# A change to a kernel

A Trainium2 kernel in raw Bass. Each change is traced through the code before it is run; then its result is given, and at the end why.

## The inputs

From the reference program:

~~~python
kernel_name = 'mk_adaln_d1_jaxref_r4_bde05e'
_drawn_inputs = setup_inputs
def setup_inputs(seed: int=0):
    np.random.seed(seed)
    _w = jnp.asarray
    def _L0_attn_setup():
        import jax, jax.numpy as jnp
        import numpy as np
        ROPE_THETA = 10000.0
        def _apply_rope(x, theta=ROPE_THETA):
            L, d_k = (x.shape[-2], x.shape[-1])
            inv_freq = 1.0 / theta ** (jnp.arange(0, d_k, 2, dtype=jnp.float32) / d_k)
            ang = jnp.arange(L, dtype=jnp.float32)[:, None] * inv_freq[None, :]
            ang = jnp.repeat(ang, 2, axis=-1)
            xr = x.reshape(x.shape[:-1] + (d_k // 2, 2))
            rot = jnp.stack((-xr[..., 1], xr[..., 0]), axis=-1).reshape(x.shape)
            return x * jnp.cos(ang) + rot * jnp.sin(ang)
        key = jax.random.key(seed)
        k1, k2, k3 = jax.random.split(key, 3)
        B, L, D = (2, 512, 512)
        std_qkv = np.sqrt(2.0 / (D + 3 * D)).astype(np.float32)
        std_o = np.sqrt(2.0 / (D + D)).astype(np.float32)
        return {'x': jax.random.normal(k1, (B, L, D), dtype=jnp.float32), 'W_qkv': jax.random.normal(k2, (3 * D, D), dtype=jnp.float32) * std_qkv, 'W_o': jax.random.normal(k3, (D, D), dtype=jnp.float32) * std_o}
    _L0_attn_in = _L0_attn_setup()
    def _L0_ffn_setup():
        import jax, jax.numpy as jnp
        import numpy as np
        TOP_K = 2
        key = jax.random.key(seed)
        k0, k1, k2, k3 = jax.random.split(key, 4)
        B, S, D, E, H = (4, 256, 512, 16, 256)
        x = jax.random.normal(k0, (B, S, D), jnp.float32) * 0.02
        Wg = jax.random.normal(k1, (E, D), jnp.float32) * 0.02
        balance_bias = jnp.zeros((E,), jnp.float32)
        W1 = jax.random.normal(k2, (E, D, H), jnp.float32) * 0.02
        W2 = jax.random.normal(k3, (E, H, D), jnp.float32) * 0.02
        return {'x': x, 'Wg': Wg, 'balance_bias': balance_bias, 'W1': W1, 'W2': W2}
    _L0_ffn_in = _L0_ffn_setup()
    _L0_c = _w((lambda *s: np.random.randn(*s).astype(np.float32) * 0.05)(4, 512))
    _L0_wmod = _w((lambda *s: np.random.randn(*s).astype(np.float32) * 0.05)(512, 6 * 512) * 512 ** (-0.5))
    _d = {'L0_attn_x': _L0_attn_in['x'], 'L0_attn_W_qkv': _L0_attn_in['W_qkv'], 'L0_attn_W_o': _L0_attn_in['W_o'], 'L0_ffn_Wg': _L0_ffn_in['Wg'], 'L0_ffn_balance_bias': _L0_ffn_in['balance_bias'], 'L0_ffn_W1': _L0_ffn_in['W1'], 'L0_ffn_W2': _L0_ffn_in['W2'], 'L0_c': _L0_c, 'L0_wmod': _L0_wmod}
    _x0 = _d['L0_attn_x']
    _d['L0_attn_x'] = jax.random.normal(jax.random.fold_in(jax.random.key(seed), 1), (4, 1024, 512), dtype=_x0.dtype)
    del _x0
    return _d
def setup_inputs(seed=0):
    import zlib
    import numpy as np
    out = dict(_drawn_inputs(seed))
    spreads = {'L0_ffn_balance_bias': (0.0, 0.8)}
    factors = {'L0_attn_W_qkv': 3.076,
     'L0_attn_W_o': 2.773,
     'L0_ffn_Wg': 4.448,
     'L0_ffn_W1': 4.239,
     'L0_ffn_W2': 4.152}
    for name, (base, spread) in spreads.items():
        noise = np.random.default_rng([zlib.crc32(name.encode()), seed]).standard_normal(out[name].shape)
        drawn = base * np.exp(spread * noise) if base else spread * noise
        out[name] = jnp.asarray(drawn.astype(out[name].dtype))
    for name, factor in factors.items():
        out[name] = (out[name] * factor).astype(out[name].dtype)
    return out
~~~

## The kernel

This version passes the check below. Parts that the changes do not touch are left out, as marked.

~~~python
import concourse.bass as bass
from concourse import mybir
from contextlib import ExitStack
B, L, D, H = 4, 1024, 512, 16
DH = D // H
E, F = 16, 256
P = 128
NT = L // P
TT = B * NT
C = D // P
HG = 4
G = H // HG
QC = 512
NQC = L // QC
EPS = 1e-5
SCALE = 1.0 / float(DH) ** 0.5
MROW = 3 * DH
# ... lines 18 to 33 stand in the diff
assert len(PAIRS) == STEPS and NM == 2 * STEPS
PROJECT = {project_step(i, t): (i, t) for i in range(GROUPS) for t in range(NT)}
TURN = {step + 2: it for step, it in PROJECT.items()}
# ... lines 37 to 53 stand in the diff
LOAD_MOD2 = {STEPS * (G * b + G - 1): b for b in range(B)}
LOAD_RES = {step - 2: bt for step, bt in SECOND.items()}
# ... lines 56 to 59 left out
    if step in SCORE:
        uses.append(("max", NM * SCORE[step][0] + SCORE[step][1]))
    for kind, table in (("norm", NORM_C), ("turn", TURN), ("max_turn", MAX_TURN), ("out", SECOND),
                        ("second_t", SECOND_T), ("logits", SECOND_L)):
        if step in table:
            major, minor = table[step]
            uses.append((kind, (2 if kind == "max_turn" else NT) * major + minor))
    if step in SCORE:
        uses.append(("max", NM * SCORE[step][0] + SCORE[step][1] + 1))
    if step in PROJECT:
        uses.append(("project", NT * PROJECT[step][0] + PROJECT[step][1]))
    return uses
RING = [use for step in TIMELINE for use in uses_of(step)]
PLACE = {use: k for k, use in enumerate(RING)}
BANK = {use: k % BANKS for k, use in enumerate(RING)}
# ... lines 75 to 77 left out
def adaln_block(nc, x, w_qkv_t, w_o_t, wg_t, bal, w1, w2, c_t, w_mod, ident, masks, rope, k_ones,
# ... lines 79 to 81 left out
    ALU, ACT, AX = mybir.AluOpType, mybir.ActivationFunctionType, mybir.AxisListType
# ... lines 83 to 89 left out
    with ctx:
        def sem(name):
            return ctx.enter_context(nc.semaphore(name))
# ... lines 93 to 96 left out
        def keep(name, shape, dt=f32):
            return ctx.enter_context(nc.sbuf_tensor(name, shape, dt))
        ident_f = keep("ident_f", [P, P])
        logits = keep("logits", [P, TT, E])
        with ExitStack() as part:
            def sb(name, shape, dt=f32):
                return part.enter_context(nc.sbuf_tensor(name, shape, dt))
            w_parts = sb("w_parts", [P, 2, 2, C, 384], f32r)
# ... lines 105 to 121 stand in the diff
            x_res = sb("x_res", [P, D])
            x_hat = sb("x_hat", [P, D])
# ... lines 124 to 130 stand in the diff
            mean_var = sb("mean_var", [P, 2, 2])
            rstd = sb("rstd", [P, 2, 2])
# ... lines 133 to 140 stand in the diff
            c_exp = sb("c_exp", [P, C, B])
# ... lines 142 to 157 stand in the diff
            raw_mod_in = [sem("raw_mod_in0"), sem("raw_mod_in1")]
            const_ready, w_lo_out, w_hi_out = sem("const_ready"), sem("w_lo_out"), sem("w_hi_out")
            silu_step, mod_ps, mod_step, mod_ready, mod_out = (
                sem("silu_step"), sem("mod_ps"), sem("mod_step"), sem("mod_ready"), sem("mod_out"))
            with nc.Block() as block:
# ... lines 163 to 169 stand in the diff
                    for k in range(6):
                        if k >= 2:
                            sp.wait_ge(mod_ps, k - 1)
                        sp.dma_start(raw_mod[k % 2], w_mod[:, :, k, :]).then_inc(raw_mod_in[k % 2], 16)
                    for k in range(6):
                        sp.wait_ge(mod_ready, k + 1)
                        sp.dma_start(mod_dram[k, :, :], mod_row[k]).then_inc(mod_out, 16)
# ... lines 177 to 183 stand in the diff
                            pool.wait_ge(w_split, 1)
                        pool.dma_start(raw_w, w_qkv_t[:, 2 * half:2 * half + 2, :]).then_inc(raw_w_in, 16)
                        pool.wait_ge(w_split_hi, half + 1)
                        nc.gpsimd.tensor_tensor(w_lo_stage[half], raw_w,
                                                w_hi_stage[:, 2 * half:2 * half + 2, :].bitcast(f32),
# ... lines 189 to 194 stand in the diff
                        act.wait_ge(raw_w_in, 16 * (half + 1))
                        nc.scalar.copy(w_hi_stage[:, 2 * half:2 * half + 2, :], raw_w).then_inc(w_split_hi, 1)
                    act.wait_ge(w_split, 2)
                    for half in range(2):
# ... lines 199 to 247 left out
                def _(pe):
                    pe.wait_ge(silu_step, 4)
                    for k in range(6):
# ... lines 251 to 253 left out
                        for c in range(C):
                            mm = nc.tensor.matmul(ring[0:B, k % 2, :], c_den[:, c, :], raw_mod[k % 2][:, c, :],
                                                  start=(c == 0), stop=(c == C - 1))
                        mm.then_inc(mod_ps, 1)
            mod1_in, mod2_in = sem("mod1_in"), sem("mod2_in")
            w_parts_in = [sem("w_parts_in0"), sem("w_parts_in1")]
            x_in_s = [sem("x_in0"), sem("x_in1")]
            stat_step, rstd_step, rstd_ready = sem("stat_step"), sem("rstd_step"), sem("rstd_ready")
            stat_ready, x_hat_ready, h_ready = sem("stat_ready"), sem("x_hat_ready"), sem("h_ready")
# ... lines 263 to 273 stand in the diff
            x_hat2, h2_ready = sem("x_hat2"), sem("h2_ready")
# ... lines 275 to 281 stand in the diff
                    def load_w(i):
                        if i == 0:
                            sp.wait_ge(w_lo_out, 16 * 2 * G)
                            sp.wait_ge(w_hi_out, 16 * G)
# ... lines 286 to 301 left out
                    def load_mod2(b):
                        if b:
                            sp.wait_ge(h2_ready, b * NT)
                        for k in (GA, SB, CB):
                            sp.dma_start(mod_b[:, k, :], mod_dram[k, b:b + 1, :].to_broadcast([P, D]))\
                                .then_inc(mod2_in, 16)
                    def load_residual(b, t):
                        u = b * NT + t
# ... lines 310 to 326 stand in the diff
                        if i >= 2:
                            sp.wait_ge(st_ps, STEPS * (i - 1))
                        sp.dma_start(stack_t[MROW:MROW + 2 * HG, i % 2, 0, :, half * QC:half * QC + QC].bitcast(f32),
                                     max_row[MROW:MROW + 2 * HG, :].bitcast(f32).unsqueeze(1).to_broadcast([2 * HG, HG, QC]))\
                            .then_inc(max_in, 16)
                    for step in TIMELINE:
# ... lines 333 to 337 left out
                            load_x(*LOAD_X[step])
                        if step in LOAD_W:
# ... lines 340 to 347 stand in the diff
                            b, t = SECOND_STAT[step]
                            sp.wait_ge(x1_ready, b * NT + t + 1)
# ... lines 350 to 357 left out
                def _(pe):
                    def bank_free(use):
# ... lines 360 to 362 left out
                        kind, u = RING[k]
# ... lines 364 to 402 left out
                    def turn(i, t):
# ... lines 404 to 406 left out
                        for s in range(2):
                            mm = nc.tensor.transpose(ring[:, BANK[use], s * P:s * P + P],
                                                     rope_a[:, t % 2, s * P:s * P + P], ident_f[:, :])
                        mm.then_inc(turn_ps, 1)
                    def score_rows(i, m):
                        h, qt, kc = MAXES[m]
                        use = ("max", NM * i + m)
                        width = min((qt + 1) * P - kc * 512, 512)
# ... lines 415 to 419 left out
                        mm = nc.tensor.matmul(ring[:, BANK[use], 0:width],
# ... lines 421 to 423 left out
                        if diagonal:
                            mm = nc.tensor.matmul(ring[:, BANK[use], width - P:width], ident_b[:, :],
                                                  masks_b[:, 0, :], start=False, stop=True)
# ... lines 427 to 433 stand in the diff
                                                     max_tok[:, t, :], ident_f[:, :])
# ... lines 435 to 441 stand in the diff
                            pe.wait_ge(max_in, 16 * (2 * i + qc + 1))
                        if step >= 2:
                            pe.wait_ge(exp_ready, step - 1)
                        for j in range(2):
                            h = 2 * hp + j
                            mm = nc.tensor.matmul(pair[:, step % 2, j, q0:QC],
# ... lines 448 to 450 left out
                            if diagonal:
                                mm = nc.tensor.matmul(pair[:, step % 2, j, q0:q0 + P], ident_b[:, :],
                                                      masks_b[:, 1, :], start=False, stop=True)
# ... lines 454 to 475 stand in the diff
                        pe.wait_ge(y_ready, 2 * (G * b + G - 1) + t // (NT // 2) + 1)
                        bank_free(use)
                        for g in range(G):
                            mm = nc.tensor.matmul(ring[:, BANK[use], :], y_t[:, g, t * P:t * P + P], w_out[:, g, :],
                                                  start=(g == 0), stop=(g == G - 1))
                        mm.then_inc(o_ps, 1)
                    def second_turn(b, t):
# ... lines 483 to 485 left out
                        for c in range(C):
                            mm = nc.tensor.transpose(ring[:, BANK[use], c * P:c * P + P],
                                                     h2[:, c * P:c * P + P], ident_f[:, :])
                        mm.then_inc(h2t_ps, 1)
                    def gate_logits(b, t):
# ... lines 491 to 493 left out
                        for c in range(C):
                            mm = nc.tensor.matmul(ring[:, BANK[use], 0:E], h2_t[:, c, :], w_gate[:, c, :],
                                                  start=(c == 0), stop=(c == C - 1))
                        mm.then_inc(logit_ps, 1)
                    for step in TIMELINE:
# ... lines 499 to 506 left out
                        if step in MAX_TURN:
                            turn_max(*MAX_TURN[step])
                        if step in SECOND:
                            out_projection(*SECOND[step])
                        if step in SECOND_T:
# ... lines 512 to 518 stand in the diff
                        if step in PROJECT:
                            project(*PROJECT[step])
# ... lines 521 to 533 stand in the diff
                        if b:
                            act.wait_ge(qkv_ps, NT * (G * b - 1) + t + 1)
                        nc.scalar.copy(h_hi[:, :, t * P:t * P + P],
                                       ring[:, BANK[use], :].rearrange("p (c n) -> p c n", c=C)).then_inc(ht_hi, 1)
                    def values_of(i, t):
# ... lines 539 to 555 stand in the diff
                        act.wait_ge(max_ps, 2 * i + half + 1)
                        if i or half:
# ... lines 558 to 574 stand in the diff
                        if b or t:
                            act.wait_ge(logit_ps, b * NT + t)
                        nc.scalar.copy(h2_t[:, :, :].rearrange("p c n -> p (c n)"), ring[:, BANK[use], :])\
                            .then_inc(h2t_ready, 1)
                    def take_logits(b, t):
                        use = ("logits", b * NT + t)
                        act.wait_ge(logit_ps, b * NT + t + 1)
                        nc.scalar.copy(logits[:, b * NT + t, :], ring[:, BANK[use], 0:E]).then_inc(logit_ready, 1)
                    act.wait_ge(w_lo_out, 16 * 2 * G)
# ... lines 584 to 589 stand in the diff
                            high_parts(*TURN[step])
                        if step in MAX_TURN:
                            rows_of_max(*MAX_TURN[step])
                        if step in SECOND_T:
                            second_turned(*SECOND_T[step])
                        if step in SECOND_L:
# ... lines 596 to 601 stand in the diff
                def _(dve):
                    def maximum(i, m):
# ... lines 604 to 630 stand in the diff
                            dve.wait_ge(rstd_ready, u - 1)
# ... lines 632 to 651 left out
                    def low_norm(b, t):
                        u = b * NT + t
                        use = ("norm", u)
                        cols = slice(t * P, t * P + P)
                        dve.wait_ge(ht_hi, u + 1)
                        nc.vector.tensor_tensor(h_lo[:, :, cols], ring[:, BANK[use], :].rearrange("p (c n) -> p c n", c=C),
# ... lines 658 to 669 stand in the diff
                        use = ("project", u)
                        dve.wait_ge(v_ready, u + 1)
                        if u >= 2:
# ... lines 673 to 695 stand in the diff
                        if t == 0:
# ... lines 697 to 711 left out
                    def second_normalise(b, t):
# ... lines 713 to 722 left out
                        nc.vector.scalar_tensor_tensor(out=h2[:, :], in0=h2[:, :],
                                                       scalar=rstd2[:, u % 2, 1:2], in1=mod_b[:, SB, :],
                                                       op0=ALU.mult, op1=ALU.add).then_inc(h2_ready, 1)
# ... lines 726 to 733 stand in the diff
                            normalise(*NORM_B[step])
                        if step in SECOND_STAT:
# ... lines 736 to 743 stand in the diff
                            low_parts(*TURN[step])
                        if step in SECOND:
                            gate_output(*SECOND[step])
                        if step in SCORE:
# ... lines 748 to 788 left out
        with ExitStack() as part:
            def sb(name, shape, dt=f32):
                return part.enter_context(nc.sbuf_tensor(name, shape, dt))
# ... lines 792 to 806 left out
            with ExitStack() as inner:
                def tmp(name, shape, dt=f32):
                    return inner.enter_context(nc.sbuf_tensor(name, shape, dt))
# ... lines 810 to 828 left out
                tiles = tmp("tiles", [P, E])
# ... lines 830 to 840 left out
                tok_ps = inner.enter_context(nc.psum_tensor("tok_ps", [P, SLOTS], f32))
# ... lines 842 to 972 left out
            with ExitStack() as inner:
                def ips(name, shape):
                    return inner.enter_context(nc.psum_tensor(name, shape, f32))
# ... lines 976 to 1153 left out
def _constants(np):
    ident = np.eye(P, dtype=np.float32)
    later = np.triu(np.ones((P, P), np.float32), 1) * np.float32(-1e30)
    masks = np.ascontiguousarray(np.stack([later, later.T], 1))
    inv = np.float32(1.0) / np.float32(10000.0) ** (np.arange(0, DH, 2, dtype=np.float32) / np.float32(DH))
# ... lines 1159 to 1165 stand in the diff
    rows = lambda n: np.ascontiguousarray(np.broadcast_to(np.arange(n, dtype=np.float32), (P, n)))
    tok_ids = np.ascontiguousarray(np.arange(TT * P, dtype=np.float32).reshape(TT, P).T)
    earlier = np.triu(np.ones((P, P), np.float32), 1)
    return dict(ident=ident, masks=masks, rope=rope, k_ones=k_ones, counts=rows(P),
# ... lines 1170 to 1195 left out
~~~

## The check

Each version is built for the chip and then run in the instruction-level simulator with its race detector on. The run must end, and the outputs must be finite and agree with the reference within bounds. A version can fail by a data race, a semaphore race, a deadlock, NaN or inf, wrong values, a read of memory that it has not written, or a refusal by the build. The simulator fills memory that was never written with NaN and refuses most reads of bytes that still belong to an earlier tile.

## Change 1, to the kernel above

~~~diff
--- before.py
+++ after.py
@@ -18,16 +18,17 @@
 STEPS = 24
 GROUPS = B * G
 BANKS = 3
+PROBS = 3
 PRIMED = 1
 def project_step(i, t):
-    return STEPS * (i - 1) + 3 * t - 7
+    return STEPS * (i - 1) + 3 * t - 13
 def norm_step(b, t):
     return project_step(G * b, t) - 4
 def second_step(b, t):
     last = STEPS * (G * b + G - 1)
     return last + 12 + 3 * t if t < NT // 2 else last + STEPS + 3 + 3 * (t - NT // 2)
-PAIRS = [(qc, hp, kt) for qc in range(NQC) for hp in range(2) for kt in range(4 * (qc + 1))]
-BLOCK_END = {n: 2 * qc + hp for n, (qc, hp, kt) in enumerate(PAIRS) if kt == 4 * qc + 3}
+PAIRS = [(qc, kt, hp) for qc in range(NQC) for kt in range(4 * (qc + 1)) for hp in range(2)]
+CHUNK_END = {n: qc for n, (qc, kt, hp) in enumerate(PAIRS) if kt == 4 * qc + 3 and hp}
 MAXES = [(h, qt, kc) for qt in range(NT) for h in range(HG) for kc in range(qt // 4 + 1)]
 NM = len(MAXES)
 HALF_MAXES = [sum(qt < 4 for h, qt, kc in MAXES), NM]
@@ -37,17 +38,20 @@
 NORM_A = {norm_step(b, t): (b, t) for b in range(B) for t in range(NT)}
 NORM_B = {step + 1: bt for step, bt in NORM_A.items()}
 NORM_C = {step + 2: bt for step, bt in NORM_A.items()}
-MAX_FROM = {i: STEPS * (i - 1) + 4 for i in range(GROUPS)}
+MAX_FROM = {i: STEPS * (i - 1) + 1 for i in range(GROUPS)}
 SCORE = {MAX_FROM[i] + m // 2: (i, m - m % 2) for i in range(GROUPS) for m in range(NM)}
 MAX_COMBINE = {MAX_FROM[i] + HALF_MAXES[half] // 2: (i, half) for i in range(GROUPS) for half in range(2)}
-MAX_TURN = {step + 1: ih for step, ih in MAX_COMBINE.items()}
-TAKE = {STEPS * i + n + 1: (i, k) for i in range(GROUPS) for n, k in BLOCK_END.items()}
-SCALE_Y = {step + 1: (i, k // 2) for step, (i, k) in TAKE.items() if k % 2}
+MAX_SUM = {step + 1: ih for step, ih in MAX_COMBINE.items()}
+MAX_PARTS = {step + 2: ih for step, ih in MAX_COMBINE.items()}
+MAX_TURN = {step + 3: ih for step, ih in MAX_COMBINE.items()}
+TAKE = {STEPS * i + n + 1: (i, qc) for i in range(GROUPS) for n, qc in CHUNK_END.items()}
 SECOND = {second_step(b, t): (b, t) for b in range(B) for t in range(NT)}
 SECOND_STAT = {step + 1: bt for step, bt in SECOND.items()}
 SECOND_H = {step + 2: bt for step, bt in SECOND.items()}
 SECOND_T = {step + 3: bt for step, bt in SECOND.items()}
 SECOND_L = {step + 4: bt for step, bt in SECOND.items()}
+STACK_OUT = {step: (i, t // 2) for step, (i, t) in TURN.items() if t % 2}
+STACK_IN = {step + 1: ij for step, ij in STACK_OUT.items()}
 LOAD_X = {step - 2: bt for step, bt in NORM_A.items()}
 LOAD_W = {project_step(i, 0) - (10 if i else 5): i for i in range(GROUPS)}
 LOAD_MOD1 = {norm_step(b, 0) - 4: b for b in range(B)}
@@ -105,17 +109,16 @@
             h_hi = sb("h_hi", [P, C, L], f32r)
             h_lo = sb("h_lo", [P, C, L], f32r)
             stack_t = sb("stack_t", [P, 2, 2, HG, L], f32r)
-            parts = sb("parts", [P, 2, 4, 2 * P], f32r)
+            parts = sb("parts", [P, 4, 2 * P], f32r)
             v_tok = sb("v_tok", [P, 2, NT, HG, DH])
-            probs = sb("probs", [P, 2, 2, QC])
+            probs = sb("probs", [P, PROBS, 2, QC])
             y_t = sb("y_t", [P, G, L])
             w_out = sb("w_out", [P, G, D])
             w_gate = sb("w_gate", [P, C, E])
-            trig = sb("trig", [P, 2, NT, DH])
+            trig = sb("trig", [P, 2, 2, NT, DH])
             masks_b = sb("masks_b", [P, 2, P], bf16)
             ident_b = sb("ident_b", [P, P], bf16)
             k_ones_sb = sb("k_ones_sb", [P, HG])
-            ones = sb("ones", [P, DH])
             neg_half = sb("neg_half", [P, 1])
             mod_b = sb("mod_b", [P, 5, D])
             x_in = sb("x_in", [P, 2, D])
@@ -124,7 +127,6 @@
             x1 = sb("x1", [P, D])
             h2 = sb("h2", [P, D])
             h2_t = sb("h2_t", [P, C, P])
-            r_den = sb("r_den", [P, QC])
             rope_a = sb("rope_a", [P, 2, 2 * P])
             rope_b = sb("rope_b", [P, 2 * P])
             stats = sb("stats", [P, 2, 6])
@@ -133,8 +135,11 @@
             stats2 = sb("stats2", [P, 2, 6])
             mean_var2 = sb("mean_var2", [P, 2, 2])
             rstd2 = sb("rstd2", [P, 2, 2])
-            neg_max = sb("neg_max", [P, NT, HG])
-            neg_max2 = sb("neg_max2", [P, NT // 2, HG])
+            neg_max = sb("neg_max", [P, 3, NT // 2, HG])
+            row_den = sb("row_den", [P, 3, NT // 2, HG])
+            den_at = sb("den_at", [P, 2, NT // 2, HG])
+            neg_all = sb("neg_all", [P, NT // 2, HG])
+            log_den = sb("log_den", [P, NT // 2, HG])
             max_tok = sb("max_tok", [P, NT // 2, MROW + 2 * HG])
             max_row = sb("max_row", [P, QC], f32r)
             c_sb = sb("c_sb", [P, C, B])
@@ -142,16 +147,16 @@
             c_den = sb("c_den", [P, C, B])
             ring = part.enter_context(nc.psum_tensor("ring", [P, BANKS, 512], f32))
             pair = part.enter_context(nc.psum_tensor("pair", [P, 2, 2, 512], f32))
-            yd_ps = part.enter_context(nc.psum_tensor("yd_ps", [P, QC], f32))
+            y_ps = part.enter_context(nc.psum_tensor("y_ps", [P, QC], f32))
             raw_w = y_t[:, :, :].rearrange("p g l -> p (g l)")[:, 0:2 * 1536].rearrange("p (c n) -> p c n", c=2)
             w_hi_stage = w_parts[:, :, :, :, :].rearrange("p a k c n -> p (a k c n)")\
                 .rearrange("p (c n) -> p c n", c=C)
             w_lo_stage = [buf[:, :, :].rearrange("p c l -> p (c l)")[:, 0:2 * 1536].rearrange("p (c n) -> p c n", c=2)
                           for buf in (h_hi, h_lo)]
-            raw_mod = [probs[:, :, :, :].rearrange("p a b q -> p (a b) q"),
+            raw_mod = [probs[:, 0:2, :, :].rearrange("p a b q -> p (a b) q"),
                        mod_b[:, 0:4, :]]
             mod_row = [x_in[0:B, 0, :], x_in[0:B, 1, :], x_res[0:B, :], x_hat[0:B, :], x1[0:B, :], h2[0:B, :]]
-            mod_sign, mod_size = r_den[0:B, :], h2_t[0:B, :, :].rearrange("p c n -> p (c n)")
+            mod_sign, mod_size = max_row[0:B, :].bitcast(f32), h2_t[0:B, :, :].rearrange("p c n -> p (c n)")
             masks_f = rope_a[:, 0, :].rearrange("p (k n) -> p k n", k=2)
             const_in = sem("const_in")
             raw_w_in, w_split_hi, w_split = sem("raw_w_in"), sem("w_split_hi"), sem("w_split")
@@ -163,7 +168,7 @@
                 @block.sync
                 def _(sp):
                     for k, (dst, src) in enumerate([(ident_f[:, :], ident), (masks_f[:, :, :], masks),
-                                                    (trig[:, :, :, :], rope), (k_ones_sb[:, :], k_ones),
+                                                    (trig[:, :, :, :, :], rope), (k_ones_sb[:, :], k_ones),
                                                     (w_out[:, :, :], w_o_t), (w_gate[:, :, :], wg_t),
                                                     (c_sb[:, :, :], c_t)]):
                         sp.dma_start(dst, src).then_inc(const_in, 16)
@@ -177,7 +182,6 @@
                     sp.wait_ge(mod_out, 96)
                 @block.gpsimd
                 def _(pool):
-                    nc.gpsimd.memset(ones[:, :], 1.0).then_inc(const_ready, 1)
                     nc.gpsimd.memset(neg_half[:, :], -0.5).then_inc(const_ready, 1)
                     for half in range(2):
                         if half:
@@ -189,6 +193,7 @@
                                                 ALU.subtract).then_inc(w_split, 1)
                 @block.scalar
                 def _(act):
+                    nc.scalar.preload_act_table_set("natural_log_exp_and_others")
                     act.wait_ge(const_in, 112)
                     nc.scalar.activation(c_exp[:, :, :], c_sb[:, :, :], ACT.Exp, scale=-1.0).then_inc(silu_step, 1)
                     for half in range(2):
@@ -263,11 +268,13 @@
             ht_ps, ht_hi, ht_lo = sem("ht_ps"), sem("ht_hi"), sem("ht_lo")
             qkv_ps, rope_terms, v_ready, roped = sem("qkv_ps"), sem("rope_terms"), sem("v_ready"), sem("roped")
             turn_ps, parts_hi, parts_lo = sem("turn_ps"), sem("parts_hi"), sem("parts_lo")
-            stack_in = [sem("stack_in0"), sem("stack_in1")]
-            s_ps, s_read, max_step, max_ps, max_rows, max_in = (
-                sem("s_ps"), sem("s_read"), sem("max_step"), sem("max_ps"), sem("max_rows"), sem("max_in"))
-            st_ps, exp_ready, pv_done, yd_taken, r_ready, y_ready = (
-                sem("st_ps"), sem("exp_ready"), sem("pv_done"), sem("yd_taken"), sem("r_ready"), sem("y_ready"))
+            stack_out, stack_in = sem("stack_out"), [sem("stack_in0"), sem("stack_in1")]
+            s_ps, s_max, s_read, max_ps, max_rows, max_in = (
+                sem("s_ps"), sem("s_max"), sem("s_read"), sem("max_ps"), sem("max_rows"), sem("max_in"))
+            neg_ready, den_exp, den_scaled, den_ready, log_ready, parts_of_max = (
+                sem("neg_ready"), sem("den_exp"), sem("den_scaled"), sem("den_ready"), sem("log_ready"), sem("parts_of_max"))
+            neg_all_ready, shift_ready = sem("neg_all_ready"), sem("shift_ready")
+            st_ps, exp_ready, pv_done, y_ready = sem("st_ps"), sem("exp_ready"), sem("pv_done"), sem("y_ready")
             o_ps, o_gated, x1_ready, res_in = sem("o_ps"), sem("o_gated"), sem("x1_ready"), sem("res_in")
             stat2_step, stat2_ready, rstd2_step, rstd2_ready = (
                 sem("stat2_step"), sem("stat2_ready"), sem("rstd2_step"), sem("rstd2_ready"))
@@ -275,7 +282,8 @@
             h2t_ps, h2t_ready, logit_ps, logit_ready = (
                 sem("h2t_ps"), sem("h2t_ready"), sem("logit_ps"), sem("logit_ready"))
             x1_out, h2_out = sem("x1_out"), sem("h2_out")
-            PIECES = 3 * HG
+            PIECES = 6
+            stack_dram = nc.dram_tensor("stack_dram", [GROUPS * G, P, 4, 2 * P], f32, kind="Internal").ap()
             with nc.Block() as block:
                 @block.sync
                 def _(sp):
@@ -310,17 +318,20 @@
                         if u:
                             sp.wait_ge(x1_ready, u)
                         sp.dma_start(x_res[:, :], x_tiles[u, :, :]).then_inc(res_in, 16)
+                    def parts_to_dram(i, j):
+                        sp.wait_ge(parts_lo, NT * i + 2 * j + 2)
+                        sp.dma_start(stack_dram[G * i + j, :, :, :], parts[:, :, :].bitcast(f32)).then_inc(stack_out, 16)
                     def stack_parts(i, j):
-                        sp.wait_ge(parts_lo, NT * i + 2 * j + 2)
+                        sp.wait_ge(stack_out, 16 * (G * i + j + 1))
                         if i >= 2:
-                            last = STEPS * (i - 2) + (18 + 2 * j if j < 2 else STEPS)
-                            sp.wait_ge(st_ps, last)
+                            sp.wait_ge(st_ps, STEPS * (i - 2) + (12 + 4 * j if j < 2 else STEPS))
+                        if G * i + j >= 2:
+                            sp.wait_ge(stack_in[j % 2], 16 * PIECES * (2 * i + j // 2))
                         cols = slice(2 * P * j, 2 * P * j + 2 * P)
-                        for h in range(HG):
-                            rows = slice(DH * h, DH * h + DH)
-                            for k, pieces in enumerate((slice(0, 4, 2), slice(1, 3), slice(0, 4, 3))):
-                                sp.dma_start(stack_t[DH * k:DH * k + DH, i % 2, :, h, cols].bitcast(f32),
-                                             parts[rows, j % 2, pieces, :].bitcast(f32))\
+                        for k, pieces in enumerate(((0, 2), (1, 2), (0, 3))):
+                            for s, piece in enumerate(pieces):
+                                sp.dma_start(stack_t[DH * k:DH * k + DH, i % 2, s, :, cols].bitcast(f32),
+                                             stack_dram[G * i + j, :, piece, :].rearrange("(h d) n -> d h n", d=DH))\
                                     .then_inc(stack_in[j % 2], 16)
                     def stack_max(i, half):
                         sp.wait_ge(max_rows, 2 * i + half + 1)
@@ -340,8 +351,10 @@
                             load_w(LOAD_W[step])
                         if step in LOAD_RES:
                             load_residual(*LOAD_RES[step])
-                        if step in TURN and TURN[step][1] % 2:
-                            stack_parts(TURN[step][0], TURN[step][1] // 2)
+                        if step in STACK_OUT:
+                            parts_to_dram(*STACK_OUT[step])
+                        if step in STACK_IN:
+                            stack_parts(*STACK_IN[step])
                         if step in MAX_TURN:
                             stack_max(*MAX_TURN[step])
                         if step in SECOND_STAT:
@@ -427,7 +440,7 @@
                         mm.then_inc(s_ps, 1)
                     def turn_max(i, half):
                         use = ("max_turn", 2 * i + half)
-                        pe.wait_ge(max_step, 3 * (2 * i + half + 1))
+                        pe.wait_ge(parts_of_max, 2 * (2 * i + half + 1))
                         bank_free(use)
                         for t in range(NT // 2):
                             mm = nc.tensor.transpose(ring[0:MROW + 2 * HG, BANK[use], t * P:t * P + P],
@@ -435,7 +448,7 @@
                         mm.then_inc(max_ps, 1)
                     def score_columns(step):
                         i, n = divmod(step, STEPS)
-                        qc, hp, kt = PAIRS[n]
+                        qc, kt, hp = PAIRS[n]
                         q0 = max(0, kt * P - qc * QC)
                         diagonal = kt * P >= qc * QC
                         if kt == 0 and hp == 0:
@@ -454,22 +467,18 @@
                         mm.then_inc(st_ps, 1)
                     def values(step):
                         i, n = divmod(step, STEPS)
-                        qc, hp, kt = PAIRS[n]
+                        qc, kt, hp = PAIRS[n]
                         q0 = max(0, kt * P - qc * QC)
                         first, last = kt == 0, kt == 4 * qc + 3
-                        if n == 0:
+                        if n == 1:
                             pe.wait_ge(v_ready, NT * (i + 1))
                         pe.wait_ge(exp_ready, step + 1)
-                        if first and (i or n):
-                            pe.wait_ge(yd_taken, 2 * (4 * i + 2 * qc + hp))
-                        for j in range(2):
-                            at = 64 * hp + 32 * j
-                            nc.tensor.matmul(yd_ps[at:at + 32, q0:QC], v_tok[:, i % 2, kt, 2 * hp + j, :],
-                                             probs[:, step % 2, j, q0:QC], start=first, stop=last)
-                        for j in range(2):
-                            at = 64 - 64 * hp + 32 * j
-                            mm = nc.tensor.matmul(yd_ps[at:at + 32, q0:QC], ones[:, :],
-                                                  probs[:, step % 2, j, q0:QC], start=first, stop=last)
+                        if first and (i or qc):
+                            pe.wait_ge(y_ready, 2 * i + qc)
+                        for h in range(HG):
+                            mm = nc.tensor.matmul(y_ps[DH * h:DH * h + DH, q0:QC], v_tok[:, i % 2, kt, h, :],
+                                                  probs[:, (step - 1 + h // 2) % PROBS, h % 2, q0:QC],
+                                                  start=first, stop=last)
                         mm.then_inc(pv_done, 1)
                     def out_projection(b, t):
                         use = ("out", b * NT + t)
@@ -512,7 +521,7 @@
                             second_turn(*SECOND_T[step])
                         if step in SECOND_L:
                             gate_logits(*SECOND_L[step])
-                        if 0 <= step - 1 < STEPS * GROUPS:
+                        if 0 <= step - 1 < STEPS * GROUPS and step % 2 == 0:
                             values(step - 1)
                         if step in SCORE:
                             score_rows(SCORE[step][0], SCORE[step][1] + 1)
@@ -521,13 +530,39 @@
                 @block.scalar
                 def _(act):
                     def exponentials(step):
-                        qc, hp, kt = PAIRS[step % STEPS]
+                        qc, kt, hp = PAIRS[step % STEPS]
                         q0 = max(0, kt * P - qc * QC)
                         act.wait_ge(st_ps, step + 1)
-                        if step >= 2:
-                            act.wait_ge(pv_done, step - 1)
-                        nc.scalar.activation(probs[:, step % 2, :, q0:QC], pair[:, step % 2, :, q0:QC], ACT.Exp,
-                                             scale=SCALE).then_inc(exp_ready, 1)
+                        if step >= PROBS:
+                            act.wait_ge(pv_done, (step - PROBS) // 2 + 1)
+                        nc.scalar.activation(probs[:, step % PROBS, :, q0:QC], pair[:, step % 2, :, q0:QC], ACT.Exp)\
+                            .then_inc(exp_ready, 1)
+                    def row_sums(i, m):
+                        h, qt, kc = MAXES[m]
+                        use = ("max", NM * i + m)
+                        width = min((qt + 1) * P - kc * 512, 512)
+                        which, t = (0, qt) if qt < 4 else (1 + kc, qt - 4)
+                        act.wait_ge(s_max, NM * i + m + 1)
+                        if m == 0 and i:
+                            act.wait_ge(log_ready, 2 * i - 1)
+                        if m == HALF_MAXES[0] and i:
+                            act.wait_ge(den_ready, 2 * i)
+                        row = ring[:, BANK[use], 0:width]
+                        nc.scalar.activation(row, row, ACT.Exp, bias=neg_max[:, which, t, h:h + 1],
+                                             accum_out=row_den[:, which, t, h:h + 1]).then_inc(s_read, 1)
+                    def scale_chunks(i):
+                        act.wait_ge(neg_ready, i + 1)
+                        nc.scalar.activation(den_at[:, :, :, :], den_at[:, :, :, :], ACT.Exp).then_inc(den_exp, 1)
+                    def log_sums(i, half):
+                        if half:
+                            act.wait_ge(den_ready, 2 * i + 2)
+                            sums = den_at[:, 0, :, :]
+                        else:
+                            act.wait_ge(s_read, NM * i + HALF_MAXES[0])
+                            sums = row_den[:, 0, :, :]
+                        if i or half:
+                            act.wait_ge(parts_of_max, 2 * (2 * i + half))
+                        nc.scalar.activation(log_den[:, :, :], sums, ACT.Ln).then_inc(log_ready, 1)
                     def first_norm(b, t):
                         use = ("norm", b * NT + t)
                         act.wait_ge(ht_ps, b * NT + t + 1)
@@ -539,17 +574,17 @@
                         use = ("project", NT * i + t)
                         act.wait_ge(qkv_ps, NT * i + t + 1)
                         if i >= 2:
-                            act.wait_ge(pv_done, STEPS * (i - 2) + 16 + t + 1)
+                            act.wait_ge(pv_done, STEPS // 2 * (i - 2) + NT // 2 + t + 1)
                         nc.scalar.copy(v_tok[:, i % 2, t, :, :].rearrange("p h d -> p (h d)"),
                                        ring[:, BANK[use], 256:384]).then_inc(v_ready, 1)
                     def high_parts(i, t):
                         use = ("turn", NT * i + t)
                         j = G * i + t // 2
                         act.wait_ge(turn_ps, NT * i + t + 1)
-                        if j >= 2:
-                            act.wait_ge(stack_in[j % 2], 16 * PIECES * (j // 2))
+                        if j:
+                            act.wait_ge(stack_out, 16 * j)
                         cols = slice(t % 2 * P, t % 2 * P + P)
-                        nc.scalar.copy(parts[:, j % 2, 0:4:2, cols],
+                        nc.scalar.copy(parts[:, 0:4:2, cols],
                                        ring[:, BANK[use], 0:2 * P].rearrange("p (s n) -> p s n", s=2)).then_inc(parts_hi, 1)
                     def rows_of_max(i, half):
                         use = ("max_turn", 2 * i + half)
@@ -558,17 +593,11 @@
                             act.wait_ge(max_in, 16 * (2 * i + half))
                         nc.scalar.copy(max_row[MROW:MROW + 2 * HG, :], ring[MROW:MROW + 2 * HG, BANK[use], :])\
                             .then_inc(max_rows, 1)
-                    def take_output(i, k):
-                        qc, hp = divmod(k, 2)
-                        at = 64 * hp
-                        act.wait_ge(pv_done, STEPS * i + [n for n in BLOCK_END if BLOCK_END[n] == k][0] + 1)
+                    def take_output(i, qc):
+                        act.wait_ge(pv_done, STEPS // 2 * i + (NT // 2 if qc == 0 else STEPS // 2))
                         if i >= G:
                             act.wait_ge(o_ps, (i // G - 1) * NT + (qc + 1) * (NT // 2))
-                        if (i or qc) and hp == 0:
-                            act.wait_ge(y_ready, 2 * i + qc)
-                        nc.scalar.copy(r_den[at:at + 64, :], yd_ps[64 - at:128 - at, :]).then_inc(yd_taken, 1)
-                        nc.scalar.copy(y_t[at:at + 64, i % G, qc * QC:qc * QC + QC], yd_ps[at:at + 64, :])\
-                            .then_inc(yd_taken, 1)
+                        nc.scalar.copy(y_t[:, i % G, qc * QC:qc * QC + QC], y_ps[:, :]).then_inc(y_ready, 1)
                     def second_turned(b, t):
                         use = ("second_t", b * NT + t)
                         act.wait_ge(h2t_ps, b * NT + t + 1)
@@ -584,6 +613,8 @@
                     for step in TIMELINE:
                         if 0 <= step < STEPS * GROUPS:
                             exponentials(step)
+                        if step in SCORE:
+                            row_sums(SCORE[step][0], SCORE[step][1])
                         if step in NORM_C:
                             first_norm(*NORM_C[step])
                         if step in TURN:
@@ -596,6 +627,12 @@
                             take_logits(*SECOND_L[step])
                         if step in TAKE:
                             take_output(*TAKE[step])
+                        if step in MAX_COMBINE and MAX_COMBINE[step][1]:
+                            scale_chunks(MAX_COMBINE[step][0])
+                        if step in MAX_SUM:
+                            log_sums(*MAX_SUM[step])
+                        if step in SCORE:
+                            row_sums(SCORE[step][0], SCORE[step][1] + 1)
                         if step in PROJECT:
                             values_of(*PROJECT[step])
                 @block.vector
@@ -604,27 +641,45 @@
                         h, qt, kc = MAXES[m]
                         use = ("max", NM * i + m)
                         width = min((qt + 1) * P - kc * 512, 512)
-                        dst = neg_max2[:, qt - 4, h:h + 1] if kc else neg_max[:, qt, h:h + 1]
+                        which, t = (0, qt) if qt < 4 else (1 + kc, qt - 4)
                         dve.wait_ge(s_ps, NM * i + m + 1)
-                        nc.vector.tensor_reduce(dst, ring[:, BANK[use], 0:width], AX.X, ALU.max, negate=True)\
-                            .then_inc(s_read, 1)
-                    def max_to_parts(i, half):
+                        if m == 0 and i:
+                            dve.wait_ge(s_read, NM * (i - 1) + HALF_MAXES[0])
+                        if m == HALF_MAXES[0] and i:
+                            dve.wait_ge(s_read, NM * i)
+                        nc.vector.tensor_reduce(neg_max[:, which, t, h:h + 1], ring[:, BANK[use], 0:width], AX.X, ALU.max,
+                                                negate=True).then_inc(s_max, 1)
+                    def chunks_of_rows(i):
+                        dve.wait_ge(s_max, NM * i + NM)
+                        if i:
+                            dve.wait_ge(parts_of_max, 4 * i)
+                            dve.wait_ge(log_ready, 2 * i)
+                        nc.vector.tensor_tensor(neg_all[:, :, :], neg_max[:, 1, :, :], neg_max[:, 2, :, :], ALU.min)\
+                            .then_inc(neg_all_ready, 1)
+                        dve.wait_ge(neg_all_ready, i + 1)
+                        nc.vector.tensor_tensor(den_at[:, :, :, :], neg_all[:, :, :].unsqueeze(1).to_broadcast([P, 2, NT // 2, HG]),
+                                                neg_max[:, 1:3, :, :], ALU.subtract).then_inc(neg_ready, 1)
+                    def sum_of_chunks(i):
+                        dve.wait_ge(den_exp, i + 1)
+                        dve.wait_ge(s_read, NM * i + NM)
+                        nc.vector.tensor_tensor(den_at[:, :, :, :], den_at[:, :, :, :], row_den[:, 1:3, :, :], ALU.mult)\
+                            .then_inc(den_scaled, 1)
+                        dve.wait_ge(den_scaled, i + 1)
+                        nc.vector.tensor_tensor(den_at[:, 0, :, :], den_at[:, 0, :, :], den_at[:, 1, :, :], ALU.add)\
+                            .then_inc(den_ready, 2)
+                    def parts_of_shift(i, half):
                         u = 2 * i + half
-                        tiles = slice(half * (NT // 2), half * (NT // 2) + NT // 2)
-                        dve.wait_ge(s_read, NM * i + HALF_MAXES[half])
-                        if half:
-                            nc.vector.tensor_tensor(neg_max[:, tiles, :], neg_max[:, tiles, :], neg_max2[:, :, :], ALU.min)\
-                                .then_inc(max_step, 1)
-                        else:
-                            dve.sem_inc(max_step, 1)
-                        dve.wait_ge(max_step, 3 * u + 1)
+                        neg = neg_all[:, :, :] if half else neg_max[:, 0, :, :]
+                        dve.wait_ge(log_ready, u + 1)
+                        nc.vector.tensor_tensor(log_den[:, :, :], neg, log_den[:, :, :], ALU.subtract).then_inc(shift_ready, 1)
+                        dve.wait_ge(shift_ready, u + 1)
                         if u:
                             dve.wait_ge(max_ps, u)
-                        nc.vector.tensor_copy(max_tok[:, :, MROW:MROW + 2 * HG:2].bitcast(f32r), neg_max[:, tiles, :])\
-                            .then_inc(max_step, 1)
-                        dve.wait_ge(max_step, 3 * u + 2)
-                        nc.vector.tensor_tensor(max_tok[:, :, MROW + 1:MROW + 2 * HG:2], neg_max[:, tiles, :],
-                                                max_tok[:, :, MROW:MROW + 2 * HG:2], ALU.subtract).then_inc(max_step, 1)
+                        nc.vector.tensor_copy(max_tok[:, :, MROW:MROW + 2 * HG:2].bitcast(f32r), log_den[:, :, :])\
+                            .then_inc(parts_of_max, 1)
+                        dve.wait_ge(parts_of_max, 2 * u + 1)
+                        nc.vector.tensor_tensor(max_tok[:, :, MROW + 1:MROW + 2 * HG:2], log_den[:, :, :],
+                                                max_tok[:, :, MROW:MROW + 2 * HG:2], ALU.subtract).then_inc(parts_of_max, 1)
                     def statistics(b, t):
                         u = b * NT + t
                         if u >= 2:
@@ -658,12 +713,11 @@
                                                 h_hi[:, :, cols].bitcast(f32), ALU.subtract).then_inc(ht_lo, 1)
                     def low_parts(i, t):
                         use = ("turn", NT * i + t)
-                        j = G * i + t // 2
                         cols = slice(t % 2 * P, t % 2 * P + P)
                         dve.wait_ge(parts_hi, NT * i + t + 1)
-                        nc.vector.tensor_tensor(parts[:, j % 2, 1:4:2, cols],
+                        nc.vector.tensor_tensor(parts[:, 1:4:2, cols],
                                                 ring[:, BANK[use], 0:2 * P].rearrange("p (s n) -> p s n", s=2),
-                                                parts[:, j % 2, 0:4:2, cols].bitcast(f32), ALU.subtract)\
+                                                parts[:, 0:4:2, cols].bitcast(f32), ALU.subtract)\
                             .then_inc(parts_lo, 1)
                     def rope(i, t):
                         u = NT * i + t
@@ -673,23 +727,17 @@
                             dve.wait_ge(turn_ps, u - 1)
                         if u:
                             dve.wait_ge(roped, u)
-                        qk = ring[:, BANK[use], 0:256].rearrange("p (h d) -> p h d", d=DH)
-                        nc.vector.tensor_tensor(rope_a[:, t % 2, :].rearrange("p (h d) -> p h d", d=DH), qk,
-                                                trig[:, 0, t, :].unsqueeze(1).to_broadcast([P, 2 * HG, DH]),
+                        qk = ring[:, BANK[use], 0:256].rearrange("p (s h d) -> p s h d", s=2, d=DH)
+                        nc.vector.tensor_tensor(rope_a[:, t % 2, :].rearrange("p (s h d) -> p s h d", s=2, d=DH), qk,
+                                                trig[:, 0, :, t, :].unsqueeze(2).to_broadcast([P, 2, HG, DH]),
                                                 ALU.mult).then_inc(rope_terms, 1)
                         for half in range(2):
                             lo, src = 16 * half, 16 * (1 - half)
                             nc.vector.tensor_tensor(
-                                rope_b[:, :].rearrange("p (h d) -> p h d", d=DH)[:, :, lo:lo + 16],
-                                qk[:, :, src:src + 16],
-                                trig[:, 1, t, lo:lo + 16].unsqueeze(1).to_broadcast([P, 2 * HG, 16]),
+                                rope_b[:, :].rearrange("p (s h d) -> p s h d", s=2, d=DH)[:, :, :, lo:lo + 16],
+                                qk[:, :, :, src:src + 16],
+                                trig[:, 1, :, t, lo:lo + 16].unsqueeze(2).to_broadcast([P, 2, HG, 16]),
                                 ALU.mult).then_inc(rope_terms, 1)
-                    def scale_output(i, qc):
-                        part_of_y = y_t[:, i % G, qc * QC:(qc + 1) * QC]
-                        dve.wait_ge(yd_taken, 8 * i + 4 * qc + 4)
-                        nc.vector.reciprocal(r_den[:, :], r_den[:, :]).then_inc(r_ready, 1)
-                        dve.wait_ge(r_ready, 2 * i + qc + 1)
-                        nc.vector.tensor_tensor(part_of_y, part_of_y, r_den[:, :], ALU.mult).then_inc(y_ready, 1)
                     def gate_output(b, t):
                         u = b * NT + t
                         use = ("out", u)
@@ -726,8 +774,12 @@
                     for step in TIMELINE:
                         if step in SCORE:
                             maximum(SCORE[step][0], SCORE[step][1])
-                        if step in MAX_COMBINE:
-                            max_to_parts(*MAX_COMBINE[step])
+                        if step in MAX_COMBINE and MAX_COMBINE[step][1]:
+                            chunks_of_rows(MAX_COMBINE[step][0])
+                        if step in MAX_SUM and MAX_SUM[step][1]:
+                            sum_of_chunks(MAX_SUM[step][0])
+                        if step in MAX_PARTS:
+                            parts_of_shift(*MAX_PARTS[step])
                         if step in NORM_A:
                             statistics(*NORM_A[step])
                         if step in NORM_B:
@@ -736,8 +788,6 @@
                             second_statistics(*SECOND_STAT[step])
                         if step in SECOND_H:
                             second_normalise(*SECOND_H[step])
-                        if step in SCALE_Y:
-                            scale_output(*SCALE_Y[step])
                         if step in NORM_C:
                             low_norm(*NORM_C[step])
                         if step in TURN:
@@ -1159,7 +1209,8 @@
     angle = np.arange(L, dtype=np.float32)[:, None] * inv[None, :]
     cos, sin = np.cos(angle), np.sin(angle)
     rope = np.stack([np.concatenate([cos, cos], 1), np.concatenate([-sin, sin], 1)])
-    rope = np.ascontiguousarray(rope.reshape(2, NT, P, DH).transpose(2, 0, 1, 3).astype(np.float32))
+    rope = rope.astype(np.float32).reshape(2, 1, NT, P, DH) * np.array([SCALE, 1.0], np.float32).reshape(1, 2, 1, 1, 1)
+    rope = np.ascontiguousarray(rope.transpose(3, 0, 1, 2, 4))
     k_ones = np.zeros((P, HG), np.float32)
     for h in range(HG):
         k_ones[MROW + 2 * h:MROW + 2 * h + 2, h] = 1.0
~~~

### Trace

1. Hunks in order.
- Constants: `PROBS = 3`; projections 6 steps earlier; `PAIRS` becomes (qc, kt, hp); `CHUNK_END` replaces `BLOCK_END`.
- Tables: `MAX_FROM` 3 steps earlier; new `MAX_SUM`, `MAX_PARTS`, `STACK_OUT`, `STACK_IN`; `MAX_TURN` at +3; `SCALE_Y` gone.
- Buffers: `parts` single, `probs` triple, `trig` doubled; `ones`, `r_den`, `neg_max2` gone; `row_den`, `den_at`, `neg_all`, `log_den` new; `yd_ps` becomes `y_ps`.
- Setup: `raw_mod`, `mod_sign` re-aliased; one `const_ready` increment dropped; table preload added.
- Semaphores: `s_max`, `stack_out`, the `den_*` set and others added; `PIECES = 6`; `stack_dram` added.
- SP: parts go through DRAM. PE: `values` runs once per pair of steps. ACT: row sums and Ln. DVE: denominators and shift. `rope` carries SCALE for q.

2. Space. Per partition in bytes: w_parts 24576, h 32768, stack_t 65536, parts 4096, v_tok 8192, probs 12288, y_t 16384, w_out 8192, w_gate 256, trig 4096, masks_b/ident_b/k_ones/neg_half 788, mod_b 10240, x_in 4096, x_res and x_hat 4096, x1 and h2 4096, h2_t 2048, rope 3072, statistics 160, the five max/den buffers 640, max_tok 1664, max_row 2048, c 192, ident_f and logits 2560. The sum is 212084. The Trainium skill's SBUF page gives about 208 KiB. About 750 bytes remain, enough for rounding the few small tensors to 32. PSUM: ring 3 + pair 4 + y_ps 1 = 8 banks.

3. Schedule arithmetic. NM = 16 + 32 = 48. Relative to 24(i-1): projects at -13, -10, ..., 8; turns at -11, ..., 10; `STACK_OUT` at -8, -2, 4, 10 and `STACK_IN` one later. Scores: qt 0 at 1, qt 2 at 5, qt 4 at 9, qt 6 at 17. Each j arrives first: -7, -1, 5, 11. Keys are distinct modulo 24. The earliest step becomes -45; TIMELINE's definition is left out.

4. Can `parts`, now single, be overwritten too early? `high_parts` waits `stack_out, 16 * j`, that is, for all earlier blocks' DMAs; `low_parts` follows `parts_hi`; the DMA waits `parts_lo` at NT*i+2j+2. For j=1 of i=0 the wait is 16, exactly the first DMA. Only one stack_out DMA is ever in flight, so the count is unambiguous.

5. DRAM stage. Index G*i+j runs to 63 of 64. Reads wait `stack_out, 16*(G*i+j+1)`. Source `(h d) n -> d h n` is [32,4,256], matching `stack_t[32 rows, i%2, s, :, cols]`. Pairs (0,2),(1,2),(0,3) equal the old slices. Six DMAs per j agree with `PIECES = 6`. Before reuse of a parity semaphore, `stack_in[j % 2] >= 16*PIECES*(2*i + j//2)` is waited: i=0, j=2 gives 96, the whole of j=0.

6. Overwriting `stack_t` of group i-2: key tile kt=2j+1 is last read at n = 8+2(2j+1)+1 = 4j+11, so `st_ps` 12+4j suffices for j=0,1, whose queries (qc 0) end at n=7. For j≥2 the wait is 24. Row scores of i-2 precede these on PE, where matmuls complete in order.

7. Probabilities. At even step 2, `values(1)` reads probs slots 0 and 1. Step 4: slots 2 and 0. `exponentials(3)` overwrites slot 0 and waits pv_done (3-3)//2+1 = 1, met by values(1). Step 5 waits 2, from values(3) in PE step 4, which needs exp_ready 4 only. Last: step 383 waits 191, from values(381) at step 382. No cycle.

8. `y_ps`: four heads write quadrants 32h, each with its own start; `first` has q0=0, so all columns are covered. The zero region is bank × quadrant by the PSUM page, so starts do not disturb one another. `take_output` waits pv_done 12i+4 or 12i+12: values(7) is the fourth, values(23) the twelfth. The next chunk's first matmul waits y_ready 2i+qc. `out_projection`'s y_ready formula still counts one per chunk. `v_tok` reuse waits 12(i-2)+4+t+1, the qc=1 visit of kt=t, which falls at step 10+2t, before 11+3t.

9. Row sums. DVE reads the bank and increments `s_max`; ACT waits NM*i+m+1, writes the exponentials in place in fp32 (legal in PSUM) and increments `s_read`, one per use as before. `bank_free` is left out, but the total per max use is unchanged. `neg_max` overwrites wait s_read at 48(i-1)+16 and 48i; DVE's own readers are fenced by `shift_ready` and `den_exp`. `row_den[0]` waits log_ready 2i-1, which is log_sums(i-1,0); the other slices wait den_ready 2i.

10. Denominator chain for group i: step 24i+1 DVE `chunks_of_rows`, ACT `scale_chunks`; 24i+2 DVE `sum_of_chunks`, ACT `log_sums`; 24i+3 `parts_of_shift`; 24i+4 turn and stack; qc=1 columns begin at 24i+8. Could ACT block DVE? In 24i+1 ACT's row_sums(i+1,0) needs only `s_max`, which DVE gives first, and log_ready 2i+1, issued at 24(i-1)+10. In 24i+2 DVE needs den_exp from the earlier step. Row sum 1 comes after log_sums on ACT, and maximum 1 after these on DVE, so no loop closes. Half 0 runs at 9, 10, 11, 12 with s_read 48i+16.

11. Same-engine reads after writes in this chain: s_max, neg_all_ready, den_scaled, shift_ready, parts_of_max 2u+1 and s_read stand between each producer and consumer. `log_den` reuse waits parts_of_max 2(2i+half); `den_at` reuse waits log_ready 2i; `max_tok` waits max_ps u.

12. `then_inc(den_ready, 2)`: the Trainium skill says compute semaphores go by 1, so this raises a legality question. The waits 2i and 2i+2 agree with the doubled count; whether the builder objects to 2 the Trainium skill does not say beyond that line, and no printed check refuses it. It remains a small risk.

13. Values. SCALE enters q in `trig[:,0,0]` and `trig[:,1,0]`: shape (2,2,NT,P,DH) transposed to (P,2,2,NT,DH), matching `trig`. `ACT.Exp` drops its scale. shift = -M - ln(sum); chunk weights exp(m_c - M) ≤ 1, sums at least near 1, so Ln is finite. Probabilities leave normalised, replacing the reciprocal. Masked entries give 0. Exp and Ln share the preloaded set named in the ScalarE page.

14. Operands. Broadcast `trig` has three free dims (s, h, d), as do the `den_at` patterns; tensor_tensor takes three 3-D patterns. `raw_mod` over probs 0:2 is still [P,4,512]. `mod_sign` in max_row is 512 fp32 wide.

15. Removed items: `ones` had only the denominator matmuls as printed readers. `const_ready` loses one increment; printed lines show no wait on it, and the rest of that block is left out. `max_step`, `yd_taken` and `r_ready` lose all printed waits together.

16. Forecast: no printed line yields a race, cycle or wrong value. The riskiest new access is the single `parts` buffer against its outgoing DMA, closed by `act.wait_ge(stack_out, 16 * j)`. What remains is the unseen `const_ready` waits, the increment of 2 and the tight SBUF. A pass is expected.

Verdict before the run: it passes the check (chance of passing: 80 in 100).

### Result

The version passed the check. It also gave the right result on a Trainium2 chip.

## Why change 1 passed

A near version deadlocked:

~~~text
DeadlockException: Deadlock detected!
simulate(): machine quiescent with 26 timeline(s) still parked — deadlock:
  core 0 I-13663: parked on SemWait { wait: SyncWait { sync_type: semaphore, id: 135, ant_name: Some("parts_hi"), wait_mode: sem_ge_imm, wait_value: Some(13), wait_reg: None }, receive_overhead_ns: 7 }
  core 0 I-17397: parked on SemWait { wait: SyncWait { sync_type: semaphore, id: 131, ant_name: Some("rope_terms"), wait_mode: sem_ge_imm, wait_value: Some(42), wait_reg: None }, receive_overhead_ns: 35 }
[cut]
~~~

From that version to this one:

~~~diff
--- before.py
+++ after.py
@@ -545,4 +545,6 @@
                         act.wait_ge(s_max, NM * i + m + 1)
                         if m == 0 and i:
+                            act.wait_ge(log_ready, 2 * i - 1)
+                        if m == HALF_MAXES[0] and i:
                             act.wait_ge(den_ready, 2 * i)
                         row = ring[:, BANK[use], 0:width]
@@ -643,4 +645,6 @@
                         dve.wait_ge(s_ps, NM * i + m + 1)
                         if m == 0 and i:
+                            dve.wait_ge(s_read, NM * (i - 1) + HALF_MAXES[0])
+                        if m == HALF_MAXES[0] and i:
                             dve.wait_ge(s_read, NM * i)
                         nc.vector.tensor_reduce(neg_max[:, which, t, h:h + 1], ring[:, BANK[use], 0:width], AX.X, ALU.max,
~~~

The delicate place is ACT's `row_sums(i, 0)`. Step 24(i-1)+1 holds it and `scale_chunks(i-1)`, and ACT's loop runs the row sum first. A row sum must not overwrite `row_den` before the previous group has used it, but slice 0 and the later slices are consumed at different times.

Here `m == 0` waits `act.wait_ge(log_ready, 2 * i - 1)`, met by `log_sums(i-1, 0)` at 24(i-1)-14. Only `m == HALF_MAXES[0]`, at 24(i-1)+9, waits `den_ready, 2 * i`, which `sum_of_chunks(i-1)` gives at 24(i-1)+2.

The near version put the `den_ready` wait at `m == 0`. `den_ready` needs `den_exp`, which ACT issues later in the same step, so ACT waits on itself through DVE. The first case is i = 1, step 1.

The message fits. `parts_hi` 13 is `low_parts(1, 4)`, since 8+4+1 = 13, whose turn falls at step 1; ACT's `high_parts(1, 4)` stands behind the stuck row sum. `rope_terms` 42 is 3·14, the count that DVE's `rope(1, 5)` completes; that call waits `v_ready` 14 from ACT's `values_of(1, 5)` at step 2, which also stands behind the stuck row sum. The instruction that waits for 42 is in the left-out lines. ACT's own park is in the cut part, so that link is likely. The rule comes from the code: an in-order queue cannot wait for work that depends on its own later instruction.

The trace in hindsight. The forecast was right. Step 10 decided it: it asked whether ACT could block DVE in the combining step and placed `log_ready` 2i+1 at 24(i-1)+10, which recounts correctly; step 9 had the later slices waiting on `den_ready`. One detail of step 10 is off, since half 0 has a `MAX_COMBINE` entry at 9 but the printed loops skip it for half 0, so its work runs at 10, 11 and 12. The closing step ranked the single `parts` buffer as the riskiest access, while the near run shows the wait on the row sums as a place that did break. Steps 3, 9 and 15 leaned on left-out lines (TIMELINE, `bank_free`, the `const_ready` waits). The result settles the open doubts: the `den_ready` increment of 2 is accepted, about 750 bytes of SBUF suffice, and no remaining wait needs the dropped `const_ready` increment.

To carry over. When a reuse wait is added to an instruction on an in-order engine, trace its semaphore back to see whether it needs something the same engine issues later in that step. Where slices of a buffer are consumed at different times, give each slice the wait for its own consumer.
